# A change to a kernel

A Trainium2 kernel in Tile for eight cores. Each change is traced through the code before it is run; then its result is given, and at the end why.

## The reference

~~~python
import numpy as np
import jax
import jax.numpy as jnp
def _softmax(x, axis=-1):
    return jax.nn.softmax(x, axis=axis)
def _gelu(x):
    return jax.nn.gelu(x, approximate=True)
def _silu(x):
    return jax.nn.silu(x)
def _sigmoid(x):
    return jax.nn.sigmoid(x)
def _layernorm(x, axis=-1, eps=1e-05):
    m = jnp.mean(x, axis=axis, keepdims=True)
    v = jnp.var(x, axis=axis, keepdims=True)
    return (x - m) / jnp.sqrt(v + eps)
def _scatter_add(tgt, idx, src, axis=0):
    return tgt.at[idx].add(src)
def _segment_sum(src, seg, n):
    return jax.ops.segment_sum(src, seg, n)
kernel_name = 'mk_seq_preln_d1_jaxref_r4_2909f6'
def setup_float32(seed: int=0):
    np.random.seed(seed)
    _w = jnp.asarray
    def _L0_attn_setup():
        import jax, jax.numpy as jnp
        import numpy as np
        B, S, D, H = (2, 512, 256, 16)
        HD = D // H
        key = jax.random.key(0)
        k0, k1, k2 = jax.random.split(key, 3)
        return {'x': jax.random.normal(k0, (B, S, D), jnp.float32), 'qkv_w': jax.random.normal(k1, (D, 3 * D), jnp.float32) / np.sqrt(D).astype(np.float32), 'qkv_b': jnp.zeros((3 * D,), jnp.float32), 'out_w': jax.random.normal(k2, (D, D), jnp.float32) / np.sqrt(D).astype(np.float32), 'out_b': jnp.zeros((D,), jnp.float32)}
    _L0_attn_in = _L0_attn_setup()
    def _L0_ffn_setup():
        import jax, jax.numpy as jnp
        import numpy as np
        B, L, D = (2, 256, 256)
        HID, E, K = (512, 8, 2)
        key = jax.random.key(0)
        ks = jax.random.split(key, 4)
        std = 0.02
        return {'x': jax.random.normal(ks[0], (B, L, D), dtype=jnp.float32), 'router_scale': jnp.ones((D,), dtype=jnp.float32), 'router_w': jax.random.normal(ks[1], (D, E), dtype=jnp.float32) * std, 'gating_w': jax.random.normal(ks[2], (E, 2, HID, D), dtype=jnp.float32) * std, 'linear_w': jax.random.normal(ks[3], (E, HID, D), dtype=jnp.float32) * std, 'per_expert_scale': jnp.ones((E,), dtype=jnp.float32)}
    _L0_ffn_in = _L0_ffn_setup()
    _d = {'L0_attn_x': _L0_attn_in['x'], 'L0_attn_qkv_w': _L0_attn_in['qkv_w'], 'L0_attn_qkv_b': _L0_attn_in['qkv_b'], 'L0_attn_out_w': _L0_attn_in['out_w'], 'L0_attn_out_b': _L0_attn_in['out_b'], 'L0_ffn_router_scale': _L0_ffn_in['router_scale'], 'L0_ffn_router_w': _L0_ffn_in['router_w'], 'L0_ffn_gating_w': _L0_ffn_in['gating_w'], 'L0_ffn_linear_w': _L0_ffn_in['linear_w'], 'L0_ffn_per_expert_scale': _L0_ffn_in['per_expert_scale']}
    _x0 = _d['L0_attn_x']
    _d['L0_attn_x'] = jax.random.normal(jax.random.fold_in(jax.random.key(0), 1), (8, 1024, 256), dtype=_x0.dtype)
    del _x0
    return _d
def reference_float32(L0_attn_x, L0_attn_qkv_w, L0_attn_qkv_b, L0_attn_out_w, L0_attn_out_b, L0_ffn_router_scale, L0_ffn_router_w, L0_ffn_gating_w, L0_ffn_linear_w, L0_ffn_per_expert_scale):
    def _L0_attn_ref(x, qkv_w, qkv_b, out_w, out_b):
        import jax, jax.numpy as jnp
        import numpy as np
        B, S, D, H = (2, 512, 256, 16)
        HD = D // H
        b, s, d = x.shape
        h, hd = (H, d // H)
        scale = 1.0 / np.sqrt(hd).astype(np.float32)
        qkv = (x @ qkv_w + qkv_b).reshape(b, s, 3, h, hd)
        q, k, v = (qkv[:, :, 0], qkv[:, :, 1], qkv[:, :, 2])
        logits = jnp.einsum('bqhd,bkhd->bhqk', q, k)
        causal_mask = jnp.triu(jnp.ones((s, s), bool), 1)
        logits = jnp.where(causal_mask, -jnp.inf, logits) * scale
        att = jax.nn.softmax(logits, axis=-1)
        out = jnp.einsum('bhqk,bkhd->bqhd', att, v).reshape(b, s, d)
        return out @ out_w + out_b
    def _L0_ffn_ref(x, router_scale, router_w, gating_w, linear_w, per_expert_scale):
        import jax, jax.numpy as jnp
        import numpy as np
        B, L, D = (2, 256, 256)
        HID, E, K = (512, 8, 2)
        d = x.shape[-1]
        var = jnp.mean(jnp.square(x), axis=-1, keepdims=True)
        r_in = x * jax.lax.rsqrt(var + 1e-06)
        r_in = r_in * jax.lax.rsqrt(jnp.array(d, dtype=r_in.dtype)) * router_scale
        logits = jnp.dot(r_in, router_w).astype(jnp.float32)
        probs = jax.nn.softmax(logits, axis=-1)
        _, top_k_idx = jax.lax.top_k(logits, K)
        indicator = jax.nn.one_hot(top_k_idx, probs.shape[-1], dtype=probs.dtype)
        gate_weights = indicator.sum(axis=-2) * probs
        renorm = jnp.sum(gate_weights, axis=-1, keepdims=True)
        renorm = jnp.where(renorm > 0.0, renorm, 1.0)
        weights = probs / renorm
        top_k_w = jnp.take_along_axis(weights, top_k_idx, axis=-1)
        combine = jnp.einsum('blke,blk->ble', indicator, top_k_w)
        combine = combine * per_expert_scale
        gate0 = jnp.einsum('bld,ehd->bleh', x, gating_w[:, 0])
        gate1 = jnp.einsum('bld,ehd->bleh', x, gating_w[:, 1])
        act = jax.nn.gelu(gate0) * gate1
        out = jnp.einsum('bleh,ehd,ble->bld', act, linear_w, combine)
        return out.astype(x.dtype)
    x = L0_attn_x
    x = x + _L0_attn_ref(_layernorm(x, axis=-1), L0_attn_qkv_w, L0_attn_qkv_b, L0_attn_out_w, L0_attn_out_b)
    x = x + _L0_ffn_ref(_layernorm(x, axis=-1), L0_ffn_router_scale, L0_ffn_router_w, L0_ffn_gating_w, L0_ffn_linear_w, L0_ffn_per_expert_scale)
    return x
_drawn_inputs = setup_float32
def setup_float32(seed=0):
    import zlib
    import numpy as np
    out = dict(_drawn_inputs(seed))
    spreads = {'L0_attn_qkv_b': (0.0, 0.1),
     'L0_attn_out_b': (0.0, 0.1),
     'L0_ffn_router_scale': (1.0, 0.6),
     'L0_ffn_per_expert_scale': (1.0, 0.6)}
    factors = {'L0_ffn_router_w': 3.619, 'L0_ffn_gating_w': 3.128, 'L0_ffn_linear_w': 3.125}
    for name, (base, spread) in spreads.items():
        noise = np.random.default_rng([zlib.crc32(name.encode()), seed]).standard_normal(out[name].shape)
        drawn = base * np.exp(spread * noise) if base else spread * noise
        out[name] = jnp.asarray(drawn.astype(out[name].dtype))
    for name, factor in factors.items():
        out[name] = (out[name] * factor).astype(out[name].dtype)
    return out
def setup_inputs():
    return {k: jnp.asarray(v).astype(jnp.bfloat16) for k, v in setup_float32(0).items()}
def reference(**inputs):
    out = reference_float32(**{k: v.astype(jnp.float32) for k, v in inputs.items()})
    return jax.tree.map(lambda v: v.astype(jnp.bfloat16), out)
~~~

## The kernel

This version passes the check below. Parts that the changes do not touch are left out, as marked.

~~~python
import concourse.bass as bass
import concourse.tile as tile
from concourse import mybir
BF = mybir.dt.bfloat16
HF = mybir.dt.float16
F32 = mybir.dt.float32
I32 = mybir.dt.int32
U32 = mybir.dt.uint32
ALU = mybir.AluOpType
ACT = mybir.ActivationFunctionType
NT = 1024
D = 256
H = 16
HD = 16
E = 8
HID = 512
CH = 256
NCH = NT // CH
C = 128
LAST = NCH - 1
SHIFT = -0.5
SUM_LO = 3.0e-5
SUM_HI = 60000.0
TH_SCALE = 0.5 / (64.0 * 16.0)
FW = 16
def input_shard_spec():
    return {"L0_attn_x": (("core_a", "core_b", "hbm"), None, None)}
def bcast(ap, n):
    return ap.unsqueeze(len(ap.shape)).to_broadcast(list(ap.shape) + [n])
class Buf:
    def __init__(self, name, ring, make):
        self.name, self.ring, self.make = name, ring, make
        self.spare = None
        self.tile = None
        self.writers = []
        self.left = 0
        self.end = 0.0
    def __getitem__(self, k):
        return self.tile[k]
class Ring:
    def __init__(self, n):
        self.n, self.held = n, []
    def free_at(self, k):
        k -= self.n - len(self.held)
        if k <= 0:
            return 0.0
        ends = sorted(b.end for b in self.held if not b.left)
        return ends[k - 1] if len(ends) >= k else None
    def take(self, b):
        if len(self.held) == self.n:
            self.held.remove(min((x for x in self.held if not x.left), key=lambda x: x.end))
        self.held.append(b)
class Task:
    def __init__(self, alts, reads, writes, mode, table, bias, lock):
        self.lock = lock
        self.alts, self.reads, self.writes = alts, reads, writes
        self.mode, self.table, self.bias = mode, table, bias
        self.after = []
        self.succ = []
        self.wait = 0
        self.ready = 0.0
        self.prio = 0.0
class Plan:
    LAT = {"PE": 0.2, "ACT": 0.2, "DVE": 0.1, "POOL": 0.1, "SP": 2.3, "LATE": 0.0}
    def __init__(self):
        self.tasks = []
        self.rings = {}
        self.locks = {}
        self.log = []
        self.slack = 0.7
        self.last_exp, self.over = None, False
        self.warm, self.warm_until = None, 0.0
    def buf(self, pool, shape, dt, name, tag=None, bufs=None, ring=None):
        tag = tag or name
        if tag not in self.rings:
            self.rings[tag] = Ring(ring or bufs or 1)
        kw = {} if bufs is None else {"bufs": bufs}
        return Buf(name, self.rings[tag], lambda: pool.tile(shape, dt, name=name, tag=tag, **kw))
    def task(self, alts, reads=(), writes=(), after=(), order=(), mode=None, table=None, bias=0.0, boost=0.0, lock=None, early=False):
        if lock:
            self.locks[lock] = self.locks.get(lock, 0) + 1
        t = Task(alts, list(reads), list(writes), mode, table, bias, lock)
        deps = {}
        for b in t.reads:
            for w in b.writers:
                if w is not t:
                    deps[id(w)] = w
        for w in after:
            deps[id(w)] = w
        t.boost = boost
        t.early = early
        t.order = {id(w) for w in order if id(w) not in deps}
        for w in order:
            deps[id(w)] = w
        t.after = list(deps.values())
        for w in t.after:
            w.succ.append(t)
        for b in t.writes:
            b.writers.append(t)
        for b in {id(b): b for b in t.reads + t.writes}.values():
            b.left += 1
        self.tasks.append(t)
        return t
    def cost(self, t):
        return min(c for c, _ in t.alts.values())
    def lat(self, t):
        return min(self.LAT[e] for e in t.alts)
    def run(self):
        for t in reversed(self.tasks):
            t.prio = self.cost(t) + t.bias + max([(0.0 if id(t) in s.order else self.lat(t)) + s.prio for s in t.succ], default=0.0)
            t.wait = len(t.after)
        for t in self.tasks:
            t.prio += t.boost
        free = {e: 0.0 for e in self.LAT}
        mode, table, lock = None, None, None
        ready = [t for t in self.tasks if t.wait == 0]
        done = 0
        cols = []
        while ready:
            best = None
            for e in free:
                cands = []
                for t in ready:
                    if e == "ACT" and len(t.alts) > 1 and not t.early and not self.over:
                        continue
                    if e not in t.alts or (e == "ACT" and lock and t.lock != lock):
                        continue
                    s = max(t.ready, free[e])
                    ok = True
                    need = {}
                    for b in t.writes:
                        if b.tile is None:
                            need[b.ring] = need.get(b.ring, 0) + 1
                            f = b.ring.free_at(need[b.ring])
                            if b.spare and self.over:
                                f2 = b.spare[0].free_at(1)
                                if f2 is not None and (f is None or f2 < f):
                                    f = f2
                            if f is None:
                                ok = False
                                break
                            s = max(s, f)
                    if ok:
                        c = t.alts[e][0]
                        if e == "PE" and t.mode != mode:
                            c += 0.11
                        if e == "ACT" and t.table and t.table != table:
                            c += 1.28
                        cands.append((t.prio, -s, c, t))
                if not cands:
                    continue
                cands.sort(key=lambda x: (-x[0], -x[1]))
                pick = cands[0]
                for x in cands[1:]:
                    if -pick[1] <= free[e] + 0.05:
                        break
                    if -x[1] < -pick[1] and -x[1] + x[2] <= -pick[1] + (self.slack if e == "PE" else 0.15):
                        pick = x
                if best is None or (-pick[1], -pick[0]) < (best[0], -best[3].prio):
                    best = (-pick[1], e, pick[2], pick[3])
                elif best[3] is pick[3] and -pick[1] + pick[2] < best[0] + best[2]:
                    best = (-pick[1], e, pick[2], pick[3])
            if best is None:
                raise AssertionError("plan is stuck: " + str([(t.ready, [getattr(b, "name", "") for b in t.writes]) for t in ready]) + str({k: [(b.name, b.left) for b in r.held] for k, r in self.rings.items() if len(r.held) == r.n and any(b.left for b in r.held)}))
            s, e, c, t = best
            if e == "PE":
                n = int((s - free[e] - 0.1) / 0.27)
                recent = sum(k for w, k in cols if w > free[e] - 3.4)
                n = min(n, 8, -int((recent - 3600) // 512))
                if n > 0 and mode is None and self.warm and s < self.warm_until:
                    f = self.warm[0].free_at(1)
                    if f is not None and f <= free[e] + 0.05:
                        self.warm[1](n)
                        cols.append((free[e], 512 * n))
                cols.append((s, 512 if t.mode == 32 else 3000 * c if t.mode == 33 else 1800 * c))
            for b in t.writes:
                if b.tile is None:
                    if b.spare and self.over:
                        f, f2 = b.ring.free_at(1), b.spare[0].free_at(1)
                        if f2 is not None and (f is None or f2 < f):
                            b.ring, b.make = b.spare
                    b.tile = b.make()
                    b.ring.take(b)
            t.alts[e][1]()
            self.log.append((s, e, c, t.writes[0].name if t.writes else "-"))
            end = s + c
            if e != "LATE":
                free[e] = end
            if e == "PE":
                mode = t.mode
            if e == "ACT" and t.table:
                table = t.table
            if t.lock:
                self.locks[t.lock] -= 1
                lock = t.lock if self.locks[t.lock] else None
            for b in {id(b): b for b in t.reads + t.writes}.values():
                b.left -= 1
                b.end = max(b.end, end + 0.1)
            if t is self.last_exp:
                self.over = True
            ready.remove(t)
            done += 1
            for u in t.succ:
                u.wait -= 1
                u.ready = max(u.ready, end + (0.0 if id(t) in u.order else self.LAT[e]))
                if u.wait == 0:
                    ready.append(u)
        assert done == len(self.tasks)
        self.total = max(free.values())
class K:
    def __init__(self, tc, ins, outs):
        self.tc, self.nc, self.ins, self.outs = tc, tc.nc, ins, outs
    def run(self):
        tc = self.tc
        with (
            tc.sbuf_pool(name="const", bufs=1) as self.cp,
            tc.sbuf_pool(name="work", bufs=2) as self.wp,
            tc.psum_pool(name="ps", bufs=3) as self.ps,
            tc.psum_pool(name="pm", bufs=2) as self.pm,
        ):
            with tc.manual_schedule():
                self.program()
    def c(self, shape, dt, name):
        return self.cp.tile(shape, dt, name=name, tag=name)
    def kb(self, shape, dt, name):
        return self.plan.buf(self.cp, shape, dt, name, ring=1)
    def w(self, shape, dt, name, bufs=2):
        return self.plan.buf(self.wp, shape, dt, name, bufs=bufs)
    def m(self, shape, dt, name):
        b = self.plan.buf(self.pm, shape, dt, name, tag="m", ring=2)
        b.spare = (self.plan.rings.setdefault("s", Ring(3)), lambda: self.ps.tile(shape, dt, name=name, tag="s"))
        return b
    def s(self, name):
        return self.plan.buf(self.ps, [128, 2, 512], F32, name, tag="s", ring=3)
    def T(self, eng, cost, fn, reads=(), writes=(), after=(), **kw):
        return self.plan.task({eng: (cost, fn)}, reads, writes, after, **kw)
    def token(self, reads, delay, after=()):
        b = self.plan.buf(None, None, None, f"tok{len(self.plan.tasks)}")
        b.tile = b
        self.T("LATE", delay, lambda: None, reads, [b], after)
        return b
    def evac(self, out, in_, n, reads, writes, act=False, **kw):
        nc = self.nc
        alts = {"DVE": (n / 960 + 0.07, lambda: nc.vector.tensor_copy(out(), in_()))}
        if True:
            alts["ACT"] = (n / 1200 + 0.06, lambda: nc.scalar.copy(out(), in_()))
        return self.plan.task(alts, reads, writes, **kw)
# ... lines 248 to 265 left out
    def keep_clock(self, n):
        nc = self.nc
        d = self.pm.tile([128, 512], F32, name="warm", tag="m")
        for i in range(4 * n):
            nc.tensor.matmul(d[:, i % 4 * 128:(i % 4 + 1) * 128], lhsT=self.ones[:], rhs=self.ones[:], start=True, stop=True)
# ... lines 271 to 327 left out
    def consts(self):
# ... lines 329 to 337 left out
        def mk_stats():
            nc.gpsimd.memset(self.chk[:], 0.0)
            nc.gpsimd.memset(self.okv[:], 0.0)
            nc.gpsimd.memset(self.cnt[:], 0.0)
            lon_i = self.c([128, 8], I32, "lon_i")
            nc.gpsimd.iota(lon_i[:], pattern=[[128, 8]], base=1, channel_multiplier=1)
            nc.gpsimd.tensor_scalar(self.lon[:], lon_i[:], SUM_LO, None, op0=ALU.mult)
        T("POOL", 0.8, mk_stats, [self.xtok[0]], [self.chk, self.okv, self.cnt, self.lon])
        tri = self.kb([128, 128], BF, "tri")
        def mk_tri():
            nc.gpsimd.memset(tri[:], 1.0)
            nc.gpsimd.affine_select(out=tri[:], in_=tri[:], compare_op=ALU.is_gt, fill=0.0,
                                    base=0, pattern=[[1, 128]], channel_multiplier=-1)
# ... lines 351 to 363 left out
        def mk_wr():
            for k in range(2):
                nc.vector.tensor_scalar(wr32[:, k, :], self.rw[:, k, :], self.rsc[:, k:k + 1], 64.0, op0=ALU.mult, op1=ALU.mult)
            nc.vector.tensor_copy(self.wr[:, :, 0, :], wr32[:])
            nc.vector.tensor_tensor(self.wr[:, :, 1, :], wr32[:], self.wr[:, :, 0, :], op=ALU.subtract)
# ... lines 369 to 374 left out
        def mk_pb():
            for k in range(2):
                nc.tensor.matmul(pb[:, 0:D], lhsT=self.qb[:, 4 + k:5 + k], rhs=self.wo[:, k, :], start=(k == 0), stop=(k == 1))
# ... lines 378 to 381 left out
        def split():
            nc.vector.tensor_copy(obh[:], ob32[:])
            nc.vector.tensor_tensor(obl[:], ob32[:], obh[:], op=ALU.subtract)
        T("DVE", 0.6, split, [ob32], [obh, obl])
        pbb = self.m([128, D], F32, "pbb")
        def spread():
            nc.tensor.matmul(pbb[:], lhsT=self.ones[0:1, :], rhs=obh[:], start=True, stop=False)
            nc.tensor.matmul(pbb[:], lhsT=self.ones[0:1, :], rhs=obl[:], start=False, stop=True)
# ... lines 390 to 402 left out
        for t in range(NCH - 1):
            xg = nc.dram_tensor(f"xg{t}", [E * C, D], HF)
            yg = nc.dram_tensor(f"yg{t}", [E * C, D], BF)
# ... lines 406 to 413 left out
        def stats():
            for j in range(2):
                nc.vector.bn_stats(st[:, j, :], xin(j))
            for j in range(2):
                nc.vector.bn_aggr(mv[:, j, :], st[:, j, :])
# ... lines 419 to 421 left out
        def rstd():
            nc.gpsimd.tensor_scalar(ve[:], mv[:, :, 1], 1e-5, None, op0=ALU.add)
            nc.gpsimd.tensor_tensor(rs[:], ve[:], self.mhalf[:, 0:2], op=ALU.pow)
# ... lines 425 to 432 left out
        def norm():
            for j in range(2):
                nc.vector.tensor_scalar(h[:, j, :], xt[:, j, :], mv[:, j, 0:1], rs[:, j:j + 1], op0=ALU.subtract, op1=ALU.mult)
        T("DVE", 0.55, norm, [mv, rs], [h])
        pt = self.m([128, 2, 2, 128], HF, "pt")
        def tr():
            for j in range(2):
                for k in range(2):
                    nc.tensor.transpose(pt[:, k, j, :], h[:, j, k * 128:(k + 1) * 128], self.ident[:])
# ... lines 442 to 450 left out
        def proj(ps, c0):
            for g in range(2):
                for k in range(2):
                    nc.tensor.matmul(ps[:, g, :], lhsT=self.wqkv[:, k, c0 + g * 128:c0 + (g + 1) * 128], rhs=hT[:, k, :], start=(k == 0), stop=(k == 1))
# ... lines 455 to 469 left out
        def vproj():
            for j in range(2):
                for k in range(2):
                    nc.tensor.matmul(pv[:, j, :], lhsT=hT[:, k, j * 128:(j + 1) * 128], rhs=self.wqkv[:, k, 512:768], start=(k == 0), stop=(k == 1))
# ... lines 474 to 479 left out
    def attention(self, t, exps):
# ... lines 481 to 483 left out
        for G in range(2):
            for par in range(2):
# ... lines 486 to 488 left out
                for ci, c in enumerate(cs):
# ... lines 490 to 493 left out
                    def scores(tiles=tiles, c=c, lo=lo, kT=kT, G=G, par=par):
                        for kb in range(2):
                            for s in range(4):
                                r = slice(32 * s, 32 * s + 32)
                                o = slice(0, 256) if kb == 0 else slice(256, 512 - lo)
                                nc.tensor.matmul(tiles[s // 2][:, s % 2, o], lhsT=kT[r, par, G, kb * 128:(kb + 1) * 128],
                                                 rhs=qT[r, G, (lo if kb else 0):256], start=True, stop=True, tile_position=(32 * s, 0))
# ... lines 501 to 503 left out
                    for half in range(2):
# ... lines 505 to 508 left out
                        e = T("ACT", 0.905 if c < t else 0.69,
                              lambda p=p, w=w, s=tiles[half]: nc.scalar.activation(p[:, :, 0:w], s[:, :, 0:w], ACT.Exp, scale=0.25, bias=SHIFT),
                              [tiles[half]], [p], order=hold, table="exp")
                        exps.append(e)
                        if c == t:
                            def mask(p=p):
                                dv = p[:].rearrange("p s (a b) -> p s a b", a=2)[:, :, :, 0:128]
                                nc.gpsimd.affine_select(out=dv, in_=dv, compare_op=ALU.is_ge, fill=0.0, base=0,
                                                        pattern=[[0, 2], [0, 2], [1, 128]], channel_multiplier=-1)
                            T("POOL", 0.64, mask, [p], [p])
                def av(cs=cs, pss=pss, acc=acc, G=G, par=par):
                    ops = [(ci, c, j) for ci, c in enumerate(cs) for j in range(2)]
                    for i, (ci, c, j) in enumerate(ops):
                        q0 = 128 if (c == t and j == 1) else 0
                        for s in range(4):
                            hh = 8 * G + 2 * s + par
                            nc.tensor.matmul(acc[32 * s:32 * s + 32, q0:], lhsT=self.v[c][:, j, hh, :],
                                             rhs=pss[ci][s // 2][:, s % 2, j * 256:j * 256 + 256 - q0],
                                             start=(i == 0), stop=(i == len(ops) - 1), tile_position=(0, 32 * s))
# ... lines 528 to 534 left out
                def tr(ac=ac, pt=pt):
                    for qb in range(2):
                        nc.tensor.transpose(pt[:, qb].rearrange("p s d -> p (s d)"), ac[:, qb * 128:(qb + 1) * 128], self.ident[:])
                T("PE", 0.17, tr, [ac], [pt, at])
                rec = self.w([128, 2, 4], F32, "rec")
                def norm(pt=pt, rec=rec, G=G, par=par):
                    nc.vector.reciprocal(rec[:], pt[:, :, :, HD])
                    av_ = at[:].rearrange("p j (g s a d) -> p j g a s d", g=2, s=4, a=2)[:, :, G, par]
                    nc.vector.tensor_tensor(av_, pt[:, :, :, 0:HD], bcast(rec[:], HD), op=ALU.mult)
                T("DVE", 0.45, norm, [pt], [rec, at])
                def check(rec=rec):
                    tmp = self.wp.tile([128, 2, 4], F32, name="ctmp", tag="ctmp")
                    nc.gpsimd.tensor_tensor(tmp[:], rec[:], bcast(self.lon[:, 2 * t:2 * t + 2], 4), op=ALU.mult)
                    nc.gpsimd.tensor_scalar(tmp[:], tmp[:], 1.0, None, op0=ALU.is_le)
                    nc.gpsimd.tensor_tensor(self.chk[:], self.chk[:], tmp[:], op=ALU.add)
                    nc.gpsimd.tensor_scalar(tmp[:], rec[:], 1.0 / SUM_HI, None, op0=ALU.is_ge)
                    nc.gpsimd.tensor_tensor(self.chk[:], self.chk[:], tmp[:], op=ALU.add)
                T("POOL", 0.4, check, [rec, self.lon, self.chk], [self.chk])
        return at
    def post(self, t, at):
# ... lines 555 to 557 left out
        def tr():
            for j in range(2):
                for k in range(2):
                    nc.tensor.transpose(pt[:, k, j, :], at[:, j, k * 128:(k + 1) * 128], self.ident[:])
# ... lines 562 to 565 left out
        def oproj():
            for j in range(2):
                for k in range(2):
                    nc.tensor.matmul(po[:, j, :], lhsT=aT[:, k, j * 128:(j + 1) * 128], rhs=self.wo[:, k, :], start=(k == 0), stop=(k == 1))
# ... lines 570 to 576 left out
        def norm():
            for j in range(2):
                nc.vector.tensor_scalar(h32[:, j, :], x2[:, j, :], mv[:, j, 0:1], rs[:, j:j + 1], op0=ALU.subtract, op1=ALU.mult)
# ... lines 580 to 582 left out
        def finite():
            tmp = self.wp.tile([128, 2], F32, name="ftmp", tag="ftmp")
            nc.gpsimd.tensor_scalar(tmp[:], mv[:, :, 1], 1.0e30, None, op0=ALU.is_le)
            nc.gpsimd.tensor_tensor(self.okv[:], self.okv[:], tmp[:], op=ALU.add)
        T("POOL", 0.3, finite, [mv, self.okv], [self.okv])
        rr = self.w([128, 2], F32, "rr")
        def rscale():
            nc.gpsimd.tensor_tensor(rr[:], rs[:], rs[:], op=ALU.mult)
            nc.gpsimd.tensor_tensor(rr[:], rr[:], mv[:, :, 1], op=ALU.mult)
            nc.gpsimd.tensor_scalar(rr[:], rr[:], 1e-6, None, op0=ALU.add)
            nc.gpsimd.tensor_tensor(rr[:], rr[:], self.mhalf[:, 0:2], op=ALU.pow)
# ... lines 594 to 598 left out
            def tr16(src=src, p16=p16):
                for j in range(2):
                    for k in range(2):
                        nc.tensor.transpose(p16[:, k, j, :], src[:, j, k * 128:(k + 1) * 128], self.ident[:])
# ... lines 603 to 613 left out
        def prefix():
            nc.tensor.matmul(pc[:, 0, :], lhsT=self.tri[:], rhs=sel[:, 0, :], start=True, stop=tail)
            if not tail:
                nc.tensor.matmul(pc[:, 0, :], lhsT=self.ones[0:1, :], rhs=self.ebr[:], start=False, stop=True)
            nc.tensor.matmul(pc[:, 1, :], lhsT=self.ones[:], rhs=sel[:, 0, :], start=True, stop=False)
            nc.tensor.matmul(pc[:, 1, :], lhsT=self.tri[:], rhs=sel[:, 1, :], start=False, stop=tail)
            if not tail:
                nc.tensor.matmul(pc[:, 1, :], lhsT=self.ones[0:1, :], rhs=self.ebr[:], start=False, stop=True)
            for j in range(2):
                nc.tensor.matmul(pc[:, 2, :], lhsT=self.ones[:], rhs=sel[:, j, :], start=(j == 0), stop=(j == 1))
# ... lines 624 to 630 left out
        def slots():
            tmp = self.wp.tile([128, 2, 2, 8], F32, name="tmp", tag="tmp")
            nc.vector.tensor_tensor(tmp[:], mk[:], pc[:, 0:2].unsqueeze(2).to_broadcast([128, 2, 2, 8]), op=ALU.mult)
            sl = self.wp.tile([128, 4], F32, name="sl", tag="sl")
            nc.vector.tensor_reduce(sl[:].rearrange("p (j w) -> p j w", j=2), tmp[:], axis=mybir.AxisListType.X, op=ALU.add)
            nc.vector.tensor_copy(slot[:], sl[:])
        T("DVE", 0.6, slots, [mk, pc], [slot])
        scat = []
        def scatter(j, w):
            ins_ = nc.gpsimd.indirect_dma_start(
                out=self.xg[t][:, :], out_offset=bass.IndirectOffsetOnAxis(ap=slot[:, 2 * j + w:2 * j + w + 1], axis=0),
                in_=hb[:, j, :], in_offset=None, bounds_check=E * C - 1, oob_is_err=False)
            for prev in scat:
                self.tc.declare_no_dep(ins_.ins, prev.ins, reason="rows of two scatters never coincide")
            scat.append(ins_)
# ... lines 646 to 650 left out
    def logits(self, pl, hT):
        terms = [(k, i, o) for k in range(2) for i, o in ((0, 0), (0, 1), (1, 0))]
        for j in range(2):
            for n, (k, i, o) in enumerate(terms):
                self.nc.tensor.matmul(pl[:, j, :], lhsT=hT[:, i, k, j * 128:(j + 1) * 128], rhs=self.wr[:, k, o, :],
                                      start=(n == 0), stop=(n == len(terms) - 1))
    def top2(self, pl, lg, m8, i8, mk, sel):
        nc = self.nc
        nc.vector.tensor_copy(lg[:], pl[:])
        for j in range(2):
            nc.vector.max(m8[:, j, :], lg[:, j, :])
        for j in range(2):
            nc.vector.max_index(i8[:, j, :], m8[:, j, :], lg[:, j, :])
        i2 = self.wp.tile([128, 2, 2], F32, name="i2", tag="i2")
        nc.vector.tensor_copy(i2[:], i8[:, :, 0:2])
        nc.vector.tensor_tensor(mk[:], self.iota8[:].unsqueeze(1).unsqueeze(1).to_broadcast([128, 2, 2, 8]), bcast(i2[:], 8), op=ALU.is_equal)
        nc.vector.tensor_tensor(sel[:], mk[:, :, 0, :], mk[:, :, 1, :], op=ALU.add)
    def margin(self, dl, m8, rr):
        nc = self.nc
        nc.vector.tensor_tensor(dl[:], m8[:, :, 0], m8[:, :, 1], op=ALU.subtract)
        nc.vector.tensor_tensor(dl[:], dl[:], rr[:], op=ALU.mult)
    def pair_weights(self, wt, th, mk):
        nc = self.nc
        nc.vector.tensor_scalar(wt[:, :, 0], th[:], 0.5, 0.5, op0=ALU.mult, op1=ALU.add)
        nc.vector.tensor_scalar(wt[:, :, 1], th[:], -0.5, 0.5, op0=ALU.mult, op1=ALU.add)
        tmp2 = self.wp.tile([128, 2, 2, 8], F32, name="tmp2", tag="tmp2")
        nc.vector.tensor_tensor(tmp2[:], mk[:], self.pes[:].unsqueeze(1).unsqueeze(1).to_broadcast([128, 2, 2, 8]), op=ALU.mult)
        pe = self.wp.tile([128, 2, 2], F32, name="pe", tag="pe")
        nc.vector.tensor_reduce(pe[:], tmp2[:], axis=mybir.AxisListType.X, op=ALU.add)
        nc.vector.tensor_tensor(wt[:], wt[:], pe[:], op=ALU.mult)
    def comb(self, cb, mk, wt):
        nc = self.nc
        cw = self.wp.tile([128, 2, 2, 8], F32, name="cw", tag="cw")
        nc.vector.tensor_tensor(cw[:], mk[:], bcast(wt[:], 8), op=ALU.mult)
        nc.vector.tensor_tensor(cb[:], cw[:, :, 0, :], cw[:, :, 1, :], op=ALU.add)
    def weights(self, m8, rr, mk):
        nc, T = self.nc, self.T
        dl = self.w([128, 2], F32, "dl")
        T("DVE", 0.3, lambda: self.margin(dl, m8, rr), [m8, rr], [dl])
        th = self.w([128, 2], F32, "th")
        T("ACT", 0.12, lambda: nc.scalar.activation(th[:], dl[:], ACT.Tanh, scale=TH_SCALE), [dl], [th])
        wt = self.w([128, 2, 2], F32, "wt", bufs=3)
        T("DVE", 0.85, lambda: self.pair_weights(wt, th, mk), [th, mk, self.pes], [wt])
        return wt
    def gate(self, xT, pg, e, g):
        for m in range(4):
            for k in range(2):
                self.nc.tensor.matmul(pg[:, m * C:(m + 1) * C], lhsT=self.wg[e][g][:, k, m * 128:(m + 1) * 128],
                                      rhs=xT[:, k, e * C:(e + 1) * C], start=(k == 0), stop=(k == 1))
# ... lines 700 to 722 left out
            def down(e=e, ac=ac, py=py):
                for i in range(2):
                    for m in range(4):
                        nc.tensor.matmul(py[:, i, :], lhsT=ac[:, i, m * C:(m + 1) * C], rhs=self.wl[e + i][:, m, :], start=(m == 0), stop=(m == 3))
# ... lines 727 to 735 left out
            def tr(k=k, pt=pt):
                for b in range(nb):
                    nc.tensor.transpose(pt[:, b, :], xs[:, b, k * 128:(k + 1) * 128], self.ident[:])
# ... lines 739 to 761 left out
    def gather(self, ev, res):
        with self.tc.collective(replica_groups=[list(range(8))], shared_outs=[ev], sems=1) as cc:
            (recv,) = cc.sems
            cc.remote_dma_broadcast_einops(ev, res, remote_sem=recv, repeat="R p f -> S p R f")
            cc.wait_inc(recv, 16, acquire=[ev])
    def store(self, t, j, ev):
        self.nc.sync.dma_start(out=self.outs[0][:, t * CH + j * 128:t * CH + (j + 1) * 128, :].rearrange("r p d -> p r d"),
                               in_=ev[:, :, j * D:(j + 1) * D])
    def send(self, t, res, w=2 * D):
        T = self.T
# ... lines 772 to 774 left out
        if w > 2 * D:
            self.flag = self.kb([1, 1], I32, "flag")
            def flag():
                m = self.wp.tile([1, 1], F32, name="fm", tag="fm")
                self.nc.vector.tensor_reduce(m[:], ev[0:1, :, 2 * D:2 * D + 1].rearrange("p r c -> p (r c)"), axis=mybir.AxisListType.X, op=ALU.max)
                self.nc.vector.tensor_scalar(self.flag[:], m[:], 0.5, None, op0=ALU.is_gt)
# ... lines 781 to 783 left out
    def safe(self):
        nc, tc = self.nc, self.tc
        rv = nc.values_load(self.flag[0:1, 0:1], min_val=0, max_val=1)
        with tc.If(rv > 0):
            for t in range(NCH):
                self.safe_chunk(t)
    def st(self, shape, dt, tag):
        return self.wp.tile(shape, dt, name="z" + tag, tag=tag)
    def sp(self, shape, dt, big=False):
        return (self.ps if big else self.pm).tile(shape, dt, name="zp", tag="s" if big else "m")
    def safe_chunk(self, t):
        nc, st, sp = self.nc, self.st, self.sp
        at = st([128, 2, D], HF, "at")
        for qb in range(2):
            i = 2 * t + qb
            n = 128 * (i + 1)
            for hh in range(H):
# ... lines 801 to 807 left out
                sc = self.wp.tile([128, 1024], F32, name="zsc", tag="xs", bufs=1)
# ... lines 809 to 814 left out
                p = self.wp.tile([128, 1024], HF, name="zpr", tag="p", bufs=14)
# ... lines 816 to 819 left out
                pT = self.wp.tile([128, 8, 128], HF, name="zpt", tag="p", bufs=14)
# ... lines 821 to 831 left out
        aT = self.wp.tile([128, 2, CH], HF, name="zaT", tag="aT", bufs=1)
# ... lines 833 to 851 left out
        h32 = self.wp.tile([128, 2, D], F32, name="zh32", tag="h32", bufs=1)
        hb = st([128, 2, D], HF, "hb")
        hl = self.wp.tile([128, 2, D], HF, name="zhl", tag="hl", bufs=1)
# ... lines 855 to 858 left out
        hT = self.wp.tile([128, 2, 2, CH], HF, name="zhT", tag="rT", bufs=1)
# ... lines 860 to 873 left out
        wt = self.wp.tile([128, 2, 2], F32, name="zwt", tag="wt", bufs=3)
# ... lines 875 to 877 left out
        for e in range(E):
# ... lines 879 to 883 left out
            ge = self.wp.tile([128, 4, CH], BF, name="zge", tag="p", bufs=14)
            nc.scalar.activation(ge[:], pg0[:], ACT.Gelu_apprx_tanh)
            ac = self.wp.tile([128, 4, CH], BF, name="zac", tag="p", bufs=14)
# ... lines 887 to 895 left out
        ev = self.wp.tile([128, 8, 2 * D], BF, name="zev", tag="ev", bufs=2)
# ... lines 897 to 899 left out
    def last(self, t, x2, hb, mk, sel, pc, wt):
        nc, T = self.nc, self.T
        pos = self.w([128, 2, 8], HF, "posl")
        def mkpos():
            far = self.wp.tile([128, 2, 8], F32, name="far", tag="far")
            nc.vector.tensor_scalar(far[:], sel[:], -1024.0, 1024.0, op0=ALU.mult, op1=ALU.add)
            nc.vector.tensor_tensor(pos[:], pc[:, 0:2], far[:], op=ALU.add)
# ... lines 907 to 920 left out
                def gather(q=q, k=k, pg=pg):
                    for j in range(2):
                        nc.tensor.matmul(pg[:], lhsT=hb[:, j, k * 128:(k + 1) * 128],
                                         rhs=oh[:, q, j].rearrange("p e c -> p (e c)"), start=(j == 0), stop=(j == 1))
# ... lines 925 to 935 left out
                def tr(ohw=ohw, pt=pt):
                    for e in range(4):
                        nc.tensor.transpose(pt[:, e, :], ohw[:, e, :], self.ident[:])
# ... lines 939 to 946 left out
            def gate(e, g, pg, xT):
                for m in range(4):
                    for k in range(2):
                        nc.tensor.matmul(pg[:, m * C:(m + 1) * C], lhsT=self.wg[e][g][:, k, m * 128:(m + 1) * 128],
                                         rhs=xT[:, k, e % 4 * C:(e % 4 + 1) * C], start=(k == 0), stop=(k == 1))
# ... lines 952 to 957 left out
            def down(e=e, ac=ac, py=py):
                for m in range(4):
                    nc.tensor.matmul(py[:], lhsT=ac[:, m * C:(m + 1) * C], rhs=self.wl[e][:, m, :], start=(m == 0), stop=(m == 3))
# ... lines 961 to 963 left out
            def back(e=e, ys=ys):
                for j in range(2):
                    nc.tensor.matmul(po2[:, j, 0:D], lhsT=ohT[:, j, e, :], rhs=ys[:], start=(e == 0), stop=(e == E - 1))
# ... lines 967 to 969 left out
        def oks():
            nc.gpsimd.tensor_scalar(ok[:, 0:8], self.chk[:].rearrange("p a b -> p (a b)"), 8.0 * NCH, None, op0=ALU.is_ge)
            nc.gpsimd.tensor_scalar(ok[:, 8:10], self.okv[:], float(NCH), None, op0=ALU.is_ge)
            nc.gpsimd.tensor_scalar(ok[:, 10:18], self.cnt[:], float(C), None, op0=ALU.is_le)
        T("POOL", 0.6, oks, [self.chk, self.okv, self.cnt], [ok])
        bad = self.kb([128, 1], HF, "bad")
        def bads():
            n = self.wp.tile([128, 1], F32, name="nok", tag="nok")
            nc.vector.tensor_reduce(n[:], ok[:], axis=mybir.AxisListType.X, op=ALU.add)
            nc.vector.tensor_scalar(bad[:], n[:], -1.0, 18.0, op0=ALU.mult, op1=ALU.add)
# ... lines 980 to 985 left out
def kernel(tc, ins, outs):
    K(tc, ins, outs).run()
~~~

## The check

Each version is built for the chip and then run in the instruction-level simulator with its race detector on. The run must end, and the outputs must be finite and agree with the reference within bounds. A version can fail by a data race, a semaphore race, a deadlock, NaN or inf, wrong values, a read of memory that it has not written, or a refusal by the build. The simulator fills memory that was never written with NaN and refuses most reads of bytes that still belong to an earlier tile. Tile gives a tile its slot at its first write; tiles of one tag take their slots in the order in which the code first writes them, while other ready work may be reordered; a deadlock over slots is found when the kernel is built. The race detector takes semaphore waits and drains, with what follows from them, as order. Queue order serves between TensorE's matmuls and transposes, except in the row-tile case below; on another engine it does not order a compute instruction's write after an earlier compute instruction's read, whatever the distance. It also counts as data races, when nothing orders them, two engines on one PSUM bank and 32-partition quadrant, reads included; two matmuls from different row tiles of one tiling mode into one bank and quadrant; and two Pool instructions in which different Q7 cores both read or both write the same 16 partitions, the cores being counted from each operand's start partition. A wait on an engine's compute instruction covers its earlier compute instructions. Most reads of SBUF or PSUM bytes last written under another tensor's name are refused, padding included.

## Change 1, to the kernel above

~~~diff
--- before.py
+++ after.py
@@ -18,7 +18,7 @@
 NCH = NT // CH
 C = 128
 LAST = NCH - 1
-SHIFT = -0.5
+SHIFT = 10.0
 SUM_LO = 3.0e-5
 SUM_HI = 60000.0
 TH_SCALE = 0.5 / (64.0 * 16.0)
~~~

### Trace

1. The diff has one hunk: `SHIFT = -0.5` becomes `SHIFT = 10.0`. It reaches the `bias=SHIFT` of the Exp activation in `attention`, and so the values in `p`, `acc`, `ac`, `pt`, `rec`, `at` and `self.chk`. No shape, tag, bank, semaphore, slot or cost changes.

2. Does the instruction stay legal? `nc.scalar.activation(p[:, :, 0:w], s[:, :, 0:w], ACT.Exp, scale=0.25, bias=SHIFT)` has the same operands with another constant. The Trainium skill (ScalarE: Activation LUTs) computes `func(scale * in + bias)` and allows immediates. Whether the constant is kept in a const tile prepared in `setup` is partly left out. No printed line requires a particular value, so nothing here points to a refusal.

3. Are order and space unchanged? `Plan.run` uses costs, latencies and rings, never SHIFT. The log of picks is identical, so slot order, PSUM banks and waits are those of the version before. The only data-dependent branch is `with tc.If(rv > 0)`, taken up in step 7.

4. What are the magnitudes? The layernormed input has unit variance and `qkv_w` has standard deviation 1/16 over 256 rows, so q and k have about unit variance per element, plus a bias of 0.1. A 16-term dot product has deviation about 4, and times 0.25 about 1. The exponent was about N(0,1) - 0.5 and is now about N(0,1) + 10.
   exp(10) = 22026. The fp16 limit of 65504 equals exp(11.09). A scaled logit above 1.09 therefore overflows a fp16 `p`, and about 14 percent of the logits are above it. Over hundreds of thousands of scores per head such elements are certain.

5. Is `p` fp16? Its allocation is left out. The safe path's `zpr` has tag `"p"` and dtype HF, yet that tag also carries BF tiles, so this does not settle it. Suppose `p` is BF: 22026 * e^4 is well in range and `p` stays finite. The next store must then be tested.

6. The row sum sits in column HD of each head, as `nc.vector.reciprocal(rec[:], pt[:, :, :, HD])` reads it. Chunk 0, query 0, has one key: the sum is 22026 * e^x, finite for x < 1.09. Query 1 has two keys and a mean sum near 72,600, already beyond 65504. Query 512 has 513 keys and a sum near 513 * 22026 * 1.65, about 1.9e7. Query 1023 has about 3.7e7.
   `acc` in PSUM is fp32 and could hold these. `ac` is then transposed with `self.ident`, the identity also used for HF tiles such as `h`, and `SUM_HI = 60000.0` sits just under the fp16 limit. Both fit an fp16 `ac`, whose declaration is left out. With fp16 `ac`, nearly every row's sum is inf, even if `p` were BF.

7. Does the guard rescue it? With an inf sum, `rec` is 0. The first test, `rec * lon <= 1`, yields 1; the second, `rec >= 1.0 / SUM_HI`, yields 0. A NaN `rec` would be expected to fail both comparisons. Per chunk, four (G, par) passes add at most 2 each, so `self.chk` needs 8 * 4 = 32, which is `8.0 * NCH`. It falls short, `bad` becomes positive, the flag becomes 1 and `safe_chunk` runs for all four chunks.
   The guard thus detects the range and would recompute the outputs. Its own softmax lines are left out.

8. What happens before the guard is read? It is read only after `send` of the last chunk. Until then the fast path carries the values on. If `p` holds inf, `av` multiplies inf by `v` of both signs and gives inf - inf = NaN in `acc`. If only `ac` holds inf, `pt * bcast(rec)` gives inf * 0 = NaN wherever a numerator overflowed, and the transpose itself passes inf. `at` then feeds `oproj`, `x2`, `bn_stats`, the logits and `nc.vector.max`. None of these replaces a non-finite value.

9. Could another fault come sooner? After NaN logits, `max_index` and `slot` become unreliable, and the scatter has `oob_is_err=False`. That lies downstream of the first inf, which arises in chunk 0's Exp or in the `acc` evacuation. The semaphores and banks were closed by step 3.

10. Weighing: the non-finite value in the first chunk's attention follows from the input scale on every schedule, resting on a fp16 `p` or `ac` that SUM_HI and the identity support. The fallback could make the final outputs finite, which is the remaining route to a pass if inf on the way is tolerated. The forecast is inf, then NaN, on the way through the fast path.

Verdict before the run: it produces NaN or inf (chance of passing: 17 in 100).

### Result

The version produced NaN or inf.

~~~text
concourse.bass_interp.WorkerFailure: Worker process crashed during simulation: 1 (exit code 1), 2 (exit code 1), 3 (exit code 1), 4 (exit code 1), 5 (exit code 1), 6 (exit code 1), 7 (exit code 1), 8 (exit code 1)
Worker 1 raised bass_rust.NonfiniteError: p_355 has 9163 nonfinite elements, 13.98162841796875%
(The other workers' errors are in this exception's `raised`, and on stderr.)
~~~

## Why change 1 failed

Another version passed the same check. Against the failing version:

~~~diff
--- before.py
+++ after.py
@@ -18,7 +18,7 @@
 NCH = NT // CH
 C = 128
 LAST = NCH - 1
-SHIFT = 10.0
+SHIFT = -9.0
 SUM_LO = 3.0e-5
 SUM_HI = 60000.0
 TH_SCALE = 0.5 / (64.0 * 16.0)
~~~

The Exp activation computes exp(0.25 * score + 10). exp(10) is 22026, and fp16 ends at 65504, which is exp(11.09), so every scaled score above about 1.09 becomes inf. For scores of unit spread that is about 14 percent. The message gives 9163 elements, 13.98 percent, hence a count over 65536 elements. That is half of a full `p`, whose slices in `av` cover 128 * 2 * 512 = 131072, and it equals the 128 * 2 * 2 * 128 slice that `mask` takes, so the check probably fired where `mask` reads `p`. A BF or F32 `p` would hold these values, so `p` is fp16, though its declaration is left out, and the check stops at `p` itself, before `av` or the row sum. With `SHIFT = -9.0` a scaled score must pass about 20.09 to overflow, which cures the overflow.

The price is small sums: query 0 has one key and needs exp(x - 9) of at least 3.0e-5, so x of about -1.41 or more. Some heads probably miss that, and the guard then selects the safe path (likely).

The deciding rule, that a checked read of a non-finite element ends the run, comes from the message. In the failing version the guard would see the overflow: an inf sum gives `rec` 0, which fails `1.0 / SUM_HI`, `chk` stays under 32, and `safe_chunk` recomputes every chunk. Its softmax lines are left out, and this is not run on a chip.

On a chip the guard would send the work to the safe path, and only the checker objects.

The trace in hindsight. The forecast was right. Step 4 decided it, with the limit of 1.09 and the share of 14 percent that the message confirms as 13.98. Step 5 left the type of `p` open, and step 6 turned to a fp16 `ac`; the message settles that `p` itself overflows, so the sum in `ac` was not needed. Step 7 rightly found that the guard detects the overflow, with 8 per chunk and 32 in all. That the flag is read after the last `send`, in step 8, rested on left-out lines.

To carry over. When a change moves the constant in an exponent whose result is stored in a narrow type, compare the exponent's spread with the logarithm of that type's limit. A run-time fallback does not help where the check stops at the first non-finite element.
